# A change to a kernel

A Trainium2 kernel in raw Bass. Each change is traced through the code before it is run; then its result is given, and at the end why.

## The inputs

The reference program's inputs, by name, type and shape:

~~~text
x: float32 [4, 1024, 256]
ctx_768: float32 [4, 77, 192]
L0_attn_wq: float32 [256, 256]
L0_attn_wk: float32 [256, 256]
L0_attn_wv: float32 [256, 256]
L0_attn_wo: float32 [256, 256]
L0_xattn_Wq: float32 [256, 1024]
L0_xattn_Wk: float32 [192, 1024]
L0_xattn_Wv: float32 [192, 1024]
L0_xattn_Wo: float32 [1024, 256]
L0_xattn_bo: float32 [256]
L0_ffn_Wr: float32 [256, 8]
L0_ffn_br: float32 [8]
L0_ffn_W1: float32 [8, 256, 1024]
L0_ffn_b1: float32 [8, 1024]
L0_ffn_W2: float32 [8, 1024, 256]
L0_ffn_b2: float32 [8, 256]
~~~

## The kernel

This version passes the check below. Parts that the changes do not touch are left out, as marked.

~~~python
from contextlib import ExitStack
# ... lines 2 to 7 stand in the diff
ACT = mybir.ActivationFunctionType
AX = mybir.AxisListType.X
P = 128
EPS = 1e-5
NORM_MIN = 64.0
DENOM_MIN = 1e-6
def decoder_layer(nc, x, ctx_in, wq, wk, wv, wo, Wq, Wk, Wv, Wo, bo, Wr, br, W1, b1, W2, b2, out):
    B, N, C = x.shape
    H = 16
    D = C // H
    S = 32
    NK, CE = ctx_in.shape[1:]
    CEH = CE // 2
    INNER = Wq.shape[1]
    E, _, FF = W1.shape
    T = N // P
    CT = C // P
    G = H // 4
    QW = 512
    QH = N // QW
    QUADS = G * QH * T
    HP = H // 2
    FT = FF // P
    NKEY = H * NK
    PT = -(-NKEY // P)
    LAST = NKEY - (PT - 1) * P
    ctx = ExitStack()
    with ctx:
# ... lines 36 to 84 stand in the diff
        rstd = sb("rstd", [P, T])
# ... lines 86 to 93 stand in the diff
        xsum = sb("xsum", [P, CT])
        route_s = sb("route_s", [1, E])
        route_m = sb("route_m", [1, 8])
        route_i = sb("route_i", [1, 8], U32)
# ... lines 98 to 116 stand in the diff
            dve_step=1, batch_done=4,
# ... lines 118 to 126 stand in the diff
        def after(eng, name, n):
            assert 0 < n <= PER[name]
            eng.wait_ge(sem[name], n)
        def batch_end(eng):
# ... lines 131 to 140 stand in the diff
            for i, w in enumerate((wq, wk, wv)):
                sp.dma_start(w_nat[:, i], w.rearrange("(c p) i -> p c i", p=P)).then_inc(once["weights"], 16)
            sp.wait_ge(once["setup"], 1)
            for c in range(CT):
                for g in range(G):
                    sp.dma_start(wo_pad[:, c, g, :, 0:D], wo[c * P:(c + 1) * P, g * 4 * D:(g + 1) * 4 * D]
# ... lines 147 to 167 stand in the diff
                sp.dma_start(b1_rows[:, :], b1[bass.ds(e, 1)].rearrange("a (f p) -> (a f) p", p=P)).then_inc(sem["w_in"], 16)
                sp.dma_start(b2_sb[:, :], b2[bass.ds(e, 1)].to_broadcast([P, C])).then_inc(sem["w_in"], 16)
                sp.dma_start(W2_sb, W2[bass.ds(e, 1)].rearrange("a (f p) o -> p (a f) o", p=P)).then_inc(sem["w_in"], 16)
                for half in range(2):
                    t0 = half * T // 2
                    after(sp, "y_res", t0 + T // 2)
                    sp.dma_start(out[bass.ds(b, 1)].rearrange("a (t p) c -> p (a t) c", p=P)[:, t0:t0 + T // 2],
                                 x_res[:, t0:t0 + T // 2, :]).then_inc(sem["stored"], 16)
# ... lines 176 to 183 left out
        def _(pool):
            done = [0]
            def setup(ins):
                done[0] += 1
                ins.then_inc(once["setup"], 1)
                pool.wait_ge(once["setup"], done[0])
            setup(pool.memset(wo_pad, 0.0))
# ... lines 191 to 196 stand in the diff
                                     pattern=[[-S, 4], [0, S]], channel_multiplier=1))
# ... lines 198 to 215 stand in the diff
                for q in range(QUADS):
                    after(pool, "z_out", q + 1)
                    zt = root[:, q % NBUF, 2 * QW:4 * QW]
                    pool.tensor_tensor(zt, zt, zt, ALU.mult).then_inc(sem["z_sq"], 1)
                after(pool, "xhat", 2 * T)
                pool.tensor_tensor(x_res[:, :, :], x_res[:, :, :],
                                   bo_sb[:, None, :].to_broadcast([P, T, C]), ALU.add).then_inc(sem["bo_added"], 1)
# ... lines 223 to 228 left out
        def _(act):
# ... lines 230 to 233 left out
            for i in range(2):
                act.wait_ge(once["wtr"], 4 + i)
                act.activation(woT[:, 2 * i:2 * i + 2, :], PS[:, 3 + i, :].rearrange("p (g o) -> p g o", g=2),
                               ACT.Copy).then_inc(once["wtr_out"], 1)
            for i in range(4):
# ... lines 239 to 244 stand in the diff
                    act.activation(std[:, :], meanvar[:, :, 1], ACT.Sqrt, bias=EPS).then_inc(sem["std"], 1)
                def xT_out(i, t):
                    after(act, "tr", i * T + t + 1)
                    act.activation(xT[:, :, t * P:(t + 1) * P], PS[:, t % 2, 0:C].rearrange("p (c n) -> p c n", c=CT),
                                   ACT.Copy).then_inc(sem["xt"], 1)
                layer_norm_std(0)
                xT_out(0, 0)
                for t in range(T):
# ... lines 253 to 257 left out
                    src = PS[:, 2 + t % 2, :]
# ... lines 259 to 266 stand in the diff
                    after(act, "trq", f + 1)
                    act.activation(qT[:, g, half * 512:(half + 1) * 512], PS[:, f % 2, :], ACT.Copy
                                   ).then_inc(sem["q_ready"], 1)
# ... lines 270 to 281 left out
                for q in range(QUADS):
                    square(q)
# ... lines 284 to 305 stand in the diff
                def p_out(t, i):
                    n = min(4, PT - 4 * i)
                    after(act, "ptr", 3 * t + i + 1)
                    act.activation(pT[:, t % 2, 4 * i:4 * i + n, :],
                                   PS[:, 4 + (3 * t + i) % 2, 0:n * P].rearrange("p (i q) -> p i q", i=n), ACT.Copy
# ... lines 311 to 332 left out
                                   bias=b1_sb[:, f // 2:f // 2 + 1]).then_inc(sem["h_out"], 1)
# ... lines 334 to 339 stand in the diff
                    steps[0] += 1
                    ins.then_inc(sem["dve_step"], 1)
                    after(dve, "dve_step", steps[0])
                def tile_stats(src, t):
# ... lines 344 to 359 left out
                after(dve, "x_in", 16)
                for t in range(T - 1):
                    tile_stats(x_raw, t)
                step(tile_stats(x_raw, T - 1))
# ... lines 364 to 396 stand in the diff
                                      ).then_inc(sem["g_ready"], 1)
# ... lines 398 to 411 stand in the diff
                        after(dve, "pv", q - NBUF + 1)
# ... lines 413 to 430 stand in the diff
                                      ).then_inc(sem["o_res"], 1)
# ... lines 432 to 456 left out
                for t in range(T):
                    after(dve, "xsc", t + 1)
# ... lines 459 to 466 stand in the diff
                                      pmax[:, t % 2, :].rearrange("p (c h) -> p c h", c=4)[:, :, :, None]
                                      .to_broadcast([P, 4, 4, NK]), ALU.subtract).then_inc(sem["shifted"], 1)
# ... lines 469 to 487 left out
        def _(pe):
# ... lines 489 to 496 left out
            for i in range(2):
                for g in (2 * i, 2 * i + 1):
                    for o in range(CT):
                        last = pe.transpose(PS[:, 3 + i, (g % 2) * C + o * P:(g % 2) * C + (o + 1) * P],
                                            wo_pad[:, o, g].rearrange("p j s -> p (j s)"), ident[:, :])
                last.then_inc(once["wtr"], 1)
            for i in range(4):
                if i == 3:
                    pe.wait_ge(once["wtr_out"], 1)
                for h in (2 * i, 2 * i + 1):
                    for c in range(CT):
# ... lines 508 to 514 stand in the diff
                    if i * T + t >= 2:
                        after(pe, "xt", i * T + t - 1)
                    for c in range(CT):
                        last = pe.transpose(PS[:, t % 2, c * P:(c + 1) * P], x_hat[:, t, c * P:(c + 1) * P], ident[:, :])
                    last.then_inc(sem["tr"], 1)
                transpose_x(0, 0)
                for t in range(T):
# ... lines 522 to 532 left out
                    for c in range(CT):
                        last = pe.matmul(PS[:, 4 + t % 2, 0:C], xT[:, c, t * P:(t + 1) * P], wqkvT[:, c, 2 * C:3 * C],
                                         start=(c == 0), stop=(c == CT - 1))
                    last.then_inc(sem["v"], 1)
                after(pe, "nlow", 1)
                pe.transpose(PS[0:1, 6, 0:P], norm_low[:, :], ident[:, :]).then_inc(sem["nlowT"], 1)
                after(pe, "xt", T)
# ... lines 540 to 593 stand in the diff
                    for j in range(4):
                        mm = pe.matmul(acc[j * S:(j + 1) * S, :], v_aug[:, kt, 4 * g + j, :],
                                       root[:, q % NBUF, j * QW:(j + 1) * QW], start=False, stop=(kt == T - 1),
                                       skip_group_check=True)
                    mm.then_inc(sem["pv"], 1)
# ... lines 599 to 652 stand in the diff
                        after(pe, "o_res", t - 1)
                    for g in range(G):
# ... lines 655 to 661 stand in the diff
                def x_scores(t):
                    if t >= 1:
                        after(pe, "shifted", t)
# ... lines 665 to 671 stand in the diff
                    after(pe, "xnorm", t + 1)
                    for i in range(3):
                        if 3 * t + i >= 2:
                            after(pe, "pt_out", 3 * t + i - 1)
                        for k in range(4 * i, min(4 * i + 4, PT)):
                            n = P if k < PT - 1 else LAST
                            last = pe.transpose(PS[0:n, 4 + (3 * t + i) % 2, (k % 4) * P:(k % 4 + 1) * P],
                                                prob[:, t % 3, k * P:k * P + n], ident[:, :])
# ... lines 680 to 686 stand in the diff
                    for k in range(PT):
                        n = P if k < PT - 1 else LAST
                        last = pe.matmul(PS[:, 6 + t % 2, 0:C], pT[0:n, t % 2, k, :], Nb[0:n, k, :],
# ... lines 690 to 695 stand in the diff
# ... lines 696 to 741 left out
    for i, (shape, dtype) in enumerate(_OUTS):
# ... lines 743 to 747 left out
~~~

## The check

Each version is built for the chip and then run in the instruction-level simulator with its race detector on. The run must end, and the outputs must be finite and agree with the reference within bounds. A version can fail by a data race, a semaphore race, a deadlock, NaN or inf, wrong values, a read of memory that it has not written, or a refusal by the build. The simulator fills memory that was never written with NaN and refuses most reads of bytes that still belong to an earlier tile.

## Change 1, to the kernel above

~~~diff
--- before.py
+++ after.py
@@ -2,6 +2,7 @@
 import concourse.bass as bass
 from concourse import mybir
 F32 = mybir.dt.float32
+BF16 = mybir.dt.bfloat16
 I32 = mybir.dt.int32
 U32 = mybir.dt.uint32
 ALU = mybir.AluOpType
@@ -36,49 +37,61 @@
         def sb(name, shape, dt=F32):
             return ctx.enter_context(nc.sbuf_tensor(name, shape, dt))
         ident = sb("ident", [P, P])
+        ident16 = sb("ident16", [P, P], BF16)
         wqkvT = sb("wqkvT", [P, CT, 3 * C])
         woT = sb("woT", [P, G, C])
-        WqT = sb("WqT", [P, HP, C])
-        Wk_sb = sb("Wk_sb", [CEH, 2, INNER])
-        Wv_sb = sb("Wv_sb", [CEH, 2, INNER])
-        Wo_sb = sb("Wo_sb", [P, HP, C])
         Wr_sb = sb("Wr_sb", [P, CT, E])
         br_sb = sb("br_sb", [1, E])
         bo_sb = sb("bo_sb", [P, C])
         neg_block = sb("neg_block", [P, P])
         den_pick = sb("den_pick", [P, P])
-        row_mask = sb("row_mask", [P, 1])
         x_raw = sb("x_raw", [P, T, C])
         x_res = sb("x_res", [P, T, C])
         x_hat = sb("x_hat", [P, T, C])
         xT = sb("xT", [P, CT, N])
         arena_a = sb("arena_a", [P, T * 2 * H * S])
-        feat = arena_a[:, :].rearrange("p (t h s) -> p t h s", t=T, h=2 * H)
+        feat = arena_a[:, :].rearrange("p (w g t j s) -> p w g t j s", w=2, g=G, t=T, j=4)
         m_w = CT * NKEY
-        Mb = arena_a[:, 0:m_w].rearrange("p (c h k) -> p c h k", c=CT, h=H)
+        Mb = arena_a[:, 0:m_w].rearrange("p (c k) -> p c k", c=CT)
         Nb = arena_a[:, m_w:m_w + PT * C].rearrange("p (i o) -> p i o", i=PT)
         pT = arena_a[:, m_w + PT * C:m_w + PT * C + 2 * PT * P].rearrange("p (b i q) -> p b i q", b=2, i=PT)
         v_aug = sb("v_aug", [P, T, H, S])
+        NF, NS = D + 2, 6
+        KR = NS * NF
         arena_b = sb("arena_b", [P, 2 * G * N])
+        arena_s = sb("arena_s", [P, 7680])
         qT = arena_b[:, 0:G * N].rearrange("p (g n) -> p g n", g=G)
-        kT = arena_b[:, G * N:2 * G * N].rearrange("p (g n) -> p g n", g=G)
+        opT = (arena_b[:, G * N:2 * G * N].bitcast(BF16).rearrange("p (w j n) -> p w j n", w=2, j=4),
+               arena_s[:, 0:G * N].bitcast(BF16).rearrange("p (w j n) -> p w j n", w=2, j=4))
+        n_parts = 2 * T * 4 * KR // 2
+        parts = arena_s[:, G * N:G * N + n_parts].bitcast(BF16).rearrange(
+            "p (w x s f) -> p w x s f", w=2, x=T * 4, s=NS)
+        rest = sb("rest", [P, 2, T * 4, NF])
         hT = arena_b[:, :].rearrange("p (f n) -> p f n", f=FT)
         oT = sb("oT", [P, G, N])
         NBUF = 3
         arena_t = sb("arena_t", [P, NBUF * 4 * QW])
         root = arena_t[:, :].rearrange("p (b j q) -> p b (j q)", b=NBUF, j=4)
         sq = arena_t[:, 0:2 * 2 * C].rearrange("p (b c) -> p b c", b=2)
-        kx = arena_t[:, 0:HP * NK].rearrange("p (h k) -> p h k", h=HP)
-        vx = arena_t[:, HP * NK:2 * HP * NK].rearrange("p (h k) -> p h k", h=HP)
-        n_rows = arena_t[0:NK, 2 * HP * NK:2 * HP * NK + H * C].rearrange("p (h o) -> p h o", h=H)
+        Wq_nat = arena_a[:, 0:CT * INNER].rearrange("p (c i) -> p c i", c=CT)
+        Wk_sb = arena_a[0:CEH, 2048:4096].rearrange("p (c i) -> p c i", c=2)
+        Wv_sb = arena_a[0:CEH, 4096:6144].rearrange("p (c i) -> p c i", c=2)
+        Wo_sb = arena_a[:, 6144:8192].rearrange("p (h o) -> p h o", h=HP)
+        w_nat = arena_b[:, 0:3 * CT * C].rearrange("p (w c i) -> p w c i", w=3, c=CT)
+        wo_pad = arena_b[:, 2048:2048 + CT * G * P].rearrange("p (c g j s) -> p c g j s", c=CT, g=G, j=4)
+        WqT = arena_b[:, 4096:4096 + HP * C].rearrange("p (h c) -> p h c", h=HP)
+        ctxT = arena_b[0:CEH, 6144:6144 + 2 * B * NK].rearrange("p (c b k) -> p c b k", c=2, b=B)
+        ctx_sb = arena_b[0:NK, 3072:3072 + B * CE].rearrange("p (b c) -> p b c", b=B)
+        kx = arena_t[:, 0:HP * B * NK].rearrange("p (h b k) -> p h b k", h=HP, b=B)
+        vx = arena_t[:, HP * B * NK:2 * HP * B * NK].rearrange("p (h b k) -> p h b k", h=HP, b=B)
         prob = arena_t[:, 0:3 * NKEY].rearrange("p (b k) -> p b k", b=3)
         W1_sb = arena_t[:, 0:CT * FF].rearrange("p (c f) -> p c f", c=CT)
         W2_sb = arena_t[:, CT * FF:CT * FF + FT * C].rearrange("p (f o) -> p f o", f=FT)
         Gm = sb("Gm", [P, G, P])
-        norms = sb("norms", [P, T, 2 * H])
-        one_minus = sb("one_minus", [P, T, 2 * H])
-        inv = sb("inv", [P, T, 2 * H])
-        recip_den = sb("recip_den", [P, QW])
+        norms = sb("norms", [P, 2, G, T, 4])
+        one_minus = sb("one_minus", [P, 2, G, T, 4])
+        inv = sb("inv", [P, 2, G, T, 4])
+        recip_den = x_hat[:, 0:QW // C, :].rearrange("p t c -> p (t c)")
         stats = sb("stats", [P, T, 6])
         meanvar = sb("meanvar", [P, T, 2])
         std = sb("std", [P, T])
@@ -86,8 +99,6 @@
         norm_low = sb("norm_low", [P, 1])
         low1 = sb("low1", [1, 1])
         fast_flag = sb("fast_flag", [1, 1], I32)
-        ctx_sb = sb("ctx_sb", [NK, CE])
-        ctxT = sb("ctxT", [CEH, 2, NK])
         pmax = sb("pmax", [P, 2, H])
         psumr = sb("psumr", [P, 2, H])
         pinv = sb("pinv", [P, 2, H])
@@ -98,19 +109,23 @@
         b1_rows = sb("b1_rows", [FT, P])
         b1_sb = sb("b1_sb", [P, FT])
         b2_sb = sb("b2_sb", [P, C])
-        n_dram = nc.dram_tensor("n_rows_dram", (NKEY, C), F32, kind="Internal").ap()
+        n_dram = nc.dram_tensor("n_rows_dram", (B, NKEY, C), F32, kind="Internal").ap()
+        m_dram = nc.dram_tensor("m_cols_dram", (B, C, NKEY), F32, kind="Internal").ap()
+        n_stage = [oT[0:NK, :, :].rearrange("p g n -> p (g n)").rearrange("p (h o) -> p h o", h=H),
+                   arena_s[0:NK, 0:H * C].rearrange("p (h o) -> p h o", h=H)]
+        m_stage = arena_s[:, 0:B * NKEY].rearrange("p (b h k) -> p b h k", b=B, h=H)
+        SETS = (("n", 0, 0), ("m", 0, 1), ("n", 1, 0), ("m", 1, 1), ("n", 2, 0), ("n", 3, 1))
         PS = ctx.enter_context(nc.psum_tensor("PS", [P, 8, 512], F32))
         PER = dict(
-            x_in=16, ctx_loaded=16, presets=4,
+            x_in=16, presets=4,
             stats=3, std=3, xhat=3 * T, tr=3 * T, xt=3 * T,
             qk=T, v=T, squares=T, qk_out=T, norm=T, v_out=T,
             nlow=1, nlowT=1, flag=1, scaled=2,
-            trq=2 * G, trk=2 * G, q_ready=2 * G, k_ready=2 * G, gmat=G, g_ready=G,
+            trq=2 * G, q_ready=2 * G, gmat=G, g_ready=G, split=G * 4, tr6=8 * G, op_ready=8 * G,
             sc_act=QUADS, sc_dve=QUADS, squared=QUADS, z_out=QUADS, z_sq=QUADS, rooted=QUADS, pv=QUADS,
-            acc_out=G * QH, den=G * QH, rden=G * QH, o_ready=G * QH,
+            acc_out=G * QH, den=G * QH, rden=2 * G * QH, o_ready=G * QH,
             oproj=T, o_res=T,
-            ctx_tr=1, ctx_t=1, kxp=2, vxp=2, kx_out=2, vx_out=2, mprod=8, m_out=8, nprod=HP, n_out=HP,
-            n_stored=16, n_in=32, bo_added=1,
+            mn_in=48, bo_added=1,
             xsc=T, xmax=T, shifted=T, xexp=T, xsum=T, xinv=T, xnorm=T, ptr=3 * T, pt_out=3 * T, xo=T, x_res=T,
             xs=1, rsc=1, route=1, w_in=64, b1_tr=1, b1_out=1, b2_added=1,
             h_prod=2 * FT, h_out=2 * FT, y=T, y_res=T, stored=32,
@@ -118,9 +133,9 @@
         )
         sem = {k: ctx.enter_context(nc.semaphore("s_" + k)) for k in PER}
         once = {k: ctx.enter_context(nc.semaphore("s_" + k)) for k in
-                ("weights", "setup", "wtr", "wtr_out")}
-        SETUP_STEPS = 17
-        PER["dve_step"] = 3 * (T + 2) + 3 + 6 + 3
+                ("weights", "setup", "wtr", "wtr_out", "kvx", "kvx_out", "mn", "m_out", "n_out", "mn_stored")}
+        SETUP_STEPS = 13
+        PER["dve_step"] = 3 * (T + 2) + 3 + 6 + 3 + 5 * G
         go, gone = (ctx.enter_context(nc.semaphore("s_" + k)) for k in ("go", "gone"))
         first, last_sem = sem["x_in"].num, sem["batch_done"].num
         assert last_sem - first == len(sem) - 1
@@ -131,10 +146,7 @@
             eng.drain().then_inc(sem["batch_done"], 1)
             eng.wait_ge(go, 1)
             eng.sem_inc(gone, 1)
-        w_nat = arena_b[:, 0:4 * CT * C].rearrange("p (w c i) -> p w c i", w=4, c=CT)
-        wo_pad = arena_b[:, 4 * CT * C:4 * CT * C + CT * G * P].rearrange("p (c g j s) -> p c g j s", c=CT, g=G, j=4)
-        Wq_nat = arena_a[:, 0:CT * INNER].rearrange("p (c i) -> p c i", c=CT)
-        N_WEIGHT_DMAS = 3 + CT * G + 1 + 2 + 1 + 3
+        N_WEIGHT_DMAS = 3 + CT * G + 1 + 2 + 1 + 3 + 1
         block = ctx.enter_context(nc.Block())
         @block.sync
         def _(sp):
@@ -147,21 +159,34 @@
                                  .rearrange("p (j d) -> p j d", j=4)).then_inc(once["weights"], 16)
             sp.dma_start(Wq_nat, Wq.rearrange("(c p) i -> p c i", p=P)).then_inc(once["weights"], 16)
             for dst, w in ((Wk_sb, Wk), (Wv_sb, Wv)):
-                sp.dma_start(dst[:, :, :], w.rearrange("(c p) i -> p c i", p=CEH)).then_inc(once["weights"], 16)
-            sp.dma_start(Wo_sb[:, :, :], Wo.rearrange("(h p) o -> p h o", p=P)).then_inc(once["weights"], 16)
+                sp.dma_start(dst, w.rearrange("(c p) i -> p c i", p=CEH)).then_inc(once["weights"], 16)
+            sp.dma_start(Wo_sb, Wo.rearrange("(h p) o -> p h o", p=P)).then_inc(once["weights"], 16)
             sp.dma_start(Wr_sb[:, :, :], Wr.rearrange("(c p) e -> p c e", p=P)).then_inc(once["weights"], 16)
             sp.dma_start(br_sb[:, :], br.rearrange("(a e) -> a e", a=1)).then_inc(once["weights"], 16)
             sp.dma_start(bo_sb[:, :], bo.rearrange("(a c) -> a c", a=1).to_broadcast([P, C])).then_inc(once["weights"], 16)
+            sp.dma_start(ctx_sb, ctx_in.rearrange("b k c -> k b c")).then_inc(once["weights"], 16)
+            done_n, done_m = 0, 0
+            for kind, i, st in SETS:
+                if kind == "n":
+                    done_n += H // 2
+                    sp.wait_ge(once["n_out"], done_n)
+                    sp.dma_start(n_dram[i].rearrange("(h k) o -> k h o", h=H), n_stage[st]).then_inc(once["mn_stored"], 16)
+                else:
+                    done_m += H
+                    sp.wait_ge(once["m_out"], done_m)
+                    sp.dma_start(m_dram[:, i * P:(i + 1) * P, :].rearrange("b p k -> p b k"),
+                                 m_stage.rearrange("p b h k -> p b (h k)")).then_inc(once["mn_stored"], 16)
+            sp.wait_ge(once["mn_stored"], 16 * len(SETS))
             with sp.Fori(0, B) as b:
                 sp.dma_start(x_raw[:, :, :], x[bass.ds(b, 1)].rearrange("a (t p) c -> p (a t) c", p=P)
                              ).then_inc(sem["x_in"], 16)
-                sp.dma_start(ctx_sb[:, :], ctx_in[bass.ds(b, 1)].rearrange("a k c -> (a k) c")).then_inc(sem["ctx_loaded"], 16)
-                after(sp, "n_out", HP)
-                sp.dma_start(n_dram.rearrange("(h k) o -> k h o", h=H), n_rows).then_inc(sem["n_stored"], 16)
-                after(sp, "n_stored", 16)
-                sp.dma_start(Nb[:, 0:PT - 1, :], n_dram[0:(PT - 1) * P, :].rearrange("(i p) o -> p i o", p=P)
-                             ).then_inc(sem["n_in"], 16)
-                sp.dma_start(Nb[0:LAST, PT - 1, :], n_dram[(PT - 1) * P:NKEY, :]).then_inc(sem["n_in"], 16)
+                after(sp, "split", 4 * G)
+                after(sp, "gmat", G)
+                sp.dma_start(Mb, m_dram[bass.ds(b, 1)].rearrange("a (c p) k -> p (a c) k", p=P)).then_inc(sem["mn_in"], 16)
+                sp.dma_start(Nb[:, 0:PT - 1, :], n_dram[bass.ds(b, 1), 0:(PT - 1) * P, :]
+                             .rearrange("a (i p) o -> p (a i) o", p=P)).then_inc(sem["mn_in"], 16)
+                sp.dma_start(Nb[0:LAST, PT - 1, :], n_dram[bass.ds(b, 1), (PT - 1) * P:NKEY, :]
+                             .rearrange("a p o -> (a p) o")).then_inc(sem["mn_in"], 16)
                 after(sp, "route", 1)
                 e = sp.value_load(route_i[0:1, 0:1], min_val=0, max_val=E - 1)
                 sp.dma_start(W1_sb, W1[bass.ds(e, 1)].rearrange("a (c p) f -> p (a c) f", p=P)).then_inc(sem["w_in"], 16)
@@ -191,6 +216,7 @@
             setup(pool.memset(ident[:, :], 0.0))
             setup(pool.affine_select(out=ident[:, :], in_=ident[:, :], compare_op=ALU.not_equal, fill=1.0,
                                      base=0, pattern=[[-1, P]], channel_multiplier=1))
+            setup(pool.tensor_copy(ident16[:, :], ident[:, :]))
             setup(pool.memset(den_pick[:, :], 0.0))
             pick = den_pick[:, :].rearrange("p (j m) -> p j m", j=4)
             setup(pool.affine_select(out=pick, in_=pick, compare_op=ALU.not_equal, fill=1.0, base=-D,
@@ -198,18 +224,16 @@
             setup(pool.memset(neg_block[:, :], 0.0))
             for j in range(4):
                 setup(pool.memset(neg_block[j * S:(j + 1) * S, j * S:(j + 1) * S], -1.0))
-            setup(pool.memset(row_mask[:, :], 1.0))
-            for j in range(4):
-                setup(pool.affine_select(out=row_mask[:, :], in_=row_mask[:, :], compare_op=ALU.not_equal, fill=0.0,
-                                         base=-(j * S + D + 2), pattern=[[0, 1]], channel_multiplier=1))
             setup(pool.memset(v_aug[:, :, :, D:S].rearrange("p t h s -> p (t h) s"), 0.0))
             setup(pool.memset(v_aug[:, :, :, D:D + 1].rearrange("p t h s -> p (t h) s"), 1.0))
             assert done[0] == SETUP_STEPS
-            pool.wait_ge(once["wtr_out"], 9)
+            pool.wait_ge(once["m_out"], 2 * H)
+            pool.wait_ge(once["n_out"], B * H // 2)
             with pool.Fori(0, B) as b:
-                presets = ((feat[:, :, :, D + 3:S].rearrange("p t h s -> p (t h) s"), 0.0),
-                           (feat[:, :, :, D + 2:D + 3].rearrange("p t h s -> p (t h) s"), 1.0),
-                           (feat[:, :, 0:H, D + 1:D + 2], 1.0), (feat[:, :, H:2 * H, D:D + 1], 2.0))
+                flat = feat.rearrange("p w g t j s -> p (w g t j) s")
+                half = flat.shape[1] // 2
+                presets = ((flat[:, :, D + 3:S], 0.0), (flat[:, :, D + 2:D + 3], 1.0),
+                           (flat[:, 0:half, D + 1:D + 2], 1.0), (flat[:, half:2 * half, D:D + 1], 2.0))
                 for i, (places, value) in enumerate(presets):
                     pool.memset(places, value).then_inc(sem["presets"], 1)
                     after(pool, "presets", i + 1)
@@ -239,6 +263,28 @@
                 act.wait_ge(once["wtr"], 6 + i)
                 act.activation(WqT[:, 2 * i:2 * i + 2, :], PS[:, (5 + i) % 8, :].rearrange("p (g o) -> p g o", g=2),
                                ACT.Copy).then_inc(once["wtr_out"], 1)
+            for c in range(2):
+                act.wait_ge(once["wtr"], 10 + c)
+                act.activation(ctxT[:, c], PS[0:CEH, 1 + c, 0:B * NK].rearrange("p (b k) -> p b k", b=B), ACT.Copy
+                               ).then_inc(once["wtr_out"], 1)
+            for i in range(2 * HP):
+                act.wait_ge(once["kvx"], i + 1)
+                act.activation((kx, vx)[i // HP][:, i % HP], PS[:, i % 4, 0:B * NK].rearrange("p (b k) -> p b k", b=B),
+                               ACT.Copy).then_inc(once["kvx_out"], 1)
+            at, stored = 0, 0
+            for n, (kind, i, st) in enumerate(SETS):
+                if kind == "m":
+                    at += H
+                    continue
+                if n >= 2:
+                    act.wait_ge(once["mn_stored"], 16 * (n - 1))
+                for k in range(H // 2):
+                    at += 1
+                    act.wait_ge(once["mn"], at)
+                    heads = 4 * (k // 2) + k % 2
+                    act.activation(n_stage[st][:, heads:heads + 3:2, :],
+                                   PS[0:NK, 4 + k % 4, :].rearrange("p (h o) -> p h o", h=2), ACT.Copy
+                                   ).then_inc(once["n_out"], 1)
             with act.Fori(0, B) as b:
                 def layer_norm_std(i):
                     after(act, "stats", i + 1)
@@ -259,8 +305,8 @@
                     act.activation(sq[:, t % 2, :], src, ACT.Square).then_inc(sem["squares"], 1)
                     if t == 0:
                         after(act, "presets", 4)
-                    act.activation(feat[:, t, 0:H, 0:D], src[:, 0:C].rearrange("p (h d) -> p h d", h=H), ACT.Copy)
-                    act.activation(feat[:, t, H:2 * H, 0:D], src[:, C:2 * C].rearrange("p (h d) -> p h d", h=H),
+                    act.activation(feat[:, 0, :, t, :, 0:D], src[:, 0:C].rearrange("p (g j d) -> p g j d", g=G, j=4), ACT.Copy)
+                    act.activation(feat[:, 1, :, t, :, 0:D], src[:, C:2 * C].rearrange("p (g j d) -> p g j d", g=G, j=4),
                                    ACT.Copy, scale=-4.0).then_inc(sem["qk_out"], 1)
                 for f in range(2 * G):
                     half, g = f // G, f % G
@@ -284,22 +330,6 @@
                     if q >= 1:
                         take_root(q - 1)
                 take_root(QUADS - 1)
-                after(act, "ctx_tr", 1)
-                act.activation(ctxT[:, :, :], PS[0:CEH, 0, 0:2 * NK].rearrange("p (c k) -> p c k", c=2), ACT.Copy
-                               ).then_inc(sem["ctx_t"], 1)
-                for i in range(2):
-                    after(act, "kxp", i + 1)
-                    act.activation(kx[:, 4 * i:4 * i + 4, :], PS[:, 1 + i, 0:4 * NK].rearrange("p (h k) -> p h k", h=4),
-                                   ACT.Copy).then_inc(sem["kx_out"], 1)
-                for i in range(2):
-                    after(act, "vxp", i + 1)
-                    act.activation(vx[:, 4 * i:4 * i + 4, :], PS[:, 3 + i, 0:4 * NK].rearrange("p (h k) -> p h k", h=4),
-                                   ACT.Copy).then_inc(sem["vx_out"], 1)
-                for i in range(HP):
-                    after(act, "nprod", i + 1)
-                    act.activation(n_rows[:, 4 * (i // 2) + i % 2:4 * (i // 2) + i % 2 + 3:2, :],
-                                   PS[0:NK, 2 * (i // 2 % 2) + i % 2, :].rearrange("p (h o) -> p h o", h=2), ACT.Copy
-                                   ).then_inc(sem["n_out"], 1)
                 layer_norm_std(1)
                 for t in range(T):
                     xT_out(1, t)
@@ -334,6 +364,18 @@
                 batch_end(act)
         @block.vector
         def _(dve):
+            at = 0
+            for n, (kind, i, st) in enumerate(SETS):
+                if kind == "n":
+                    at += H // 2
+                    continue
+                if n >= 2:
+                    dve.wait_ge(once["mn_stored"], 16 * (n - 1))
+                for k in range(H):
+                    at += 1
+                    dve.wait_ge(once["mn"], at)
+                    dve.tensor_scalar(m_stage[:, :, k, :], PS[:, k % 4, 0:B * NK].rearrange("p (b k) -> p b k", b=B),
+                                      float(INNER // H) ** -0.5, None, ALU.mult).then_inc(once["m_out"], 1)
             with dve.Fori(0, B) as b:
                 steps = [0]
                 def step(ins):
@@ -364,33 +406,67 @@
                 layer_norm(0, x_raw)
                 for t in range(T):
                     after(dve, "squares", t + 1)
-                    dve.tensor_reduce(norms[:, t, :], sq[:, t % 2, :].rearrange("p (h d) -> p h d", d=D), AX, ALU.add
+                    dve.tensor_reduce(norms[:, :, :, t, :].rearrange("p w g j -> p (w g) j"),
+                                      sq[:, t % 2, :].rearrange("p (h j d) -> p h j d", j=4, d=D), AX, ALU.add
                                       ).then_inc(sem["norm"], 1)
                     after(dve, "v", t + 1)
                     dve.tensor_copy(v_aug[:, t, :, 0:D], PS[:, 4 + t % 2, 0:C].rearrange("p (h d) -> p h d", h=H)
                                     ).then_inc(sem["v_out"], 1)
                 after(dve, "norm", T)
-                dve.tensor_reduce(norm_low[:, :], norms[:, :, :].rearrange("p t h -> p (t h)"), AX, ALU.min
+                norms_flat, om_flat, inv_flat = (a[:, :, :, :, :].rearrange("p w g t j -> p (w g t j)")
+                                                 for a in (norms, one_minus, inv))
+                half_n = T * H
+                flat = feat.rearrange("p w g t j s -> p (w g t j) s")
+                dve.tensor_reduce(norm_low[:, :], norms_flat, AX, ALU.min
                                   ).then_inc(sem["nlow"], 1)
-                step(dve.tensor_scalar(one_minus[:, :, :], norms[:, :, :], -1.0, 1.0, ALU.mult, ALU.add))
-                step(dve.reciprocal(inv[:, :, :], one_minus[:, :, :]))
+                step(dve.tensor_scalar(om_flat, norms_flat, -1.0, 1.0, ALU.mult, ALU.add))
+                step(dve.reciprocal(inv_flat, om_flat))
                 after(dve, "presets", 4)
-                dve.tensor_copy(feat[:, :, 0:H, D], norms[:, :, 0:H])
-                step(dve.tensor_scalar(feat[:, :, H:2 * H, D + 1], norms[:, :, H:2 * H], 2.0, None, ALU.mult))
+                dve.tensor_copy(flat[:, 0:half_n, D], norms_flat[:, 0:half_n])
+                step(dve.tensor_scalar(flat[:, half_n:2 * half_n, D + 1], norms_flat[:, half_n:2 * half_n], 2.0, None, ALU.mult))
                 after(dve, "nlowT", 1)
                 step(dve.tensor_reduce(low1[:, :], PS[0:1, 6, 0:P], AX, ALU.min))
                 dve.tensor_scalar(fast_flag[:, :], low1[:, :], NORM_MIN, None, ALU.is_ge).then_inc(sem["flag"], 1)
                 after(dve, "qk_out", T)
-                for half in range(2):
-                    part = feat[:, half * T // 2:(half + 1) * T // 2, :, 0:D + 2].rearrange("p t h s -> p (t h) s")
-                    r = inv[:, half * T // 2:(half + 1) * T // 2, :].rearrange("p t h -> p (t h)")
-                    dve.tensor_tensor(part, part, r[:, :, None].to_broadcast([P, T // 2 * 2 * H, D + 2]), ALU.mult
-                                      ).then_inc(sem["scaled"], 1)
-                for f in range(2 * G):
-                    half, g = f // G, f % G
-                    after(dve, "trk", f + 1)
-                    dve.tensor_scalar(kT[:, g, half * 512:(half + 1) * 512], PS[:, 2 + f % 2, :], row_mask[:, 0:1],
-                                      None, ALU.mult).then_inc(sem["k_ready"], 1)
+                for w in range(2):
+                    part = flat[:, w * half_n:(w + 1) * half_n, 0:NF]
+                    dve.tensor_tensor(part, part, inv_flat[:, w * half_n:(w + 1) * half_n, None]
+                                      .to_broadcast([P, half_n, NF]), ALU.mult).then_inc(sem["scaled"], 1)
+                after(dve, "scaled", 2)
+                def group(g):
+                    return feat[:, :, g, :, :, 0:NF].rearrange("p w t j s -> p w (t j) s")
+                def high_q(g):
+                    f = group(g)[:, 0]
+                    dve.tensor_copy(parts[:, 0, :, 0:4:3, :], f[:, :, None, :].to_broadcast([P, T * 4, 2, NF])
+                                    ).then_inc(sem["dve_step"], 1)
+                    dve.tensor_copy(parts[:, 0, :, 5, :], f).then_inc(sem["dve_step"], 1)
+                    steps[0] += 2
+                def high_k(g):
+                    f = group(g)[:, 1]
+                    step(dve.tensor_copy(parts[:, 1, :, 0:3, :], f[:, :, None, :].to_broadcast([P, T * 4, 3, NF])))
+                def less_high(g):
+                    step(dve.tensor_tensor(rest[:, :, :, :], group(g), parts[:, :, :, 0, :], ALU.subtract))
+                def middle(g):
+                    dve.tensor_copy(parts[:, 0, :, 1:5:3, :], rest[:, 0, :, None, :].to_broadcast([P, T * 4, 2, NF])
+                                    ).then_inc(sem["split"], 1)
+                    dve.tensor_copy(parts[:, 1, :, 3:5, :], rest[:, 1, :, None, :].to_broadcast([P, T * 4, 2, NF])
+                                    ).then_inc(sem["split"], 1)
+                    after(dve, "split", 4 * g + 2)
+                def low(g):
+                    for w, m, l in ((0, 1, 2), (1, 3, 5)):
+                        dve.tensor_tensor(parts[:, w, :, l, :], rest[:, w], parts[:, w, :, m, :], ALU.subtract
+                                          ).then_inc(sem["split"], 1)
+                def operand_out(g, e):
+                    after(dve, "tr6", 8 * g + e + 1)
+                    dve.tensor_copy(opT[g % 2][0:KR, e // 4, e % 4, :], PS[0:KR, 7, :].bitcast(BF16)
+                                    ).then_inc(sem["op_ready"], 1)
+                high_q(0)
+                high_k(0)
+                less_high(0)
+                middle(0)
+                low(0)
+                for e in range(8):
+                    operand_out(0, e)
                 for g in range(G):
                     after(dve, "gmat", g + 1)
                     dve.tensor_tensor(Gm[:, g, :], PS[:, 4 + g % 2, 0:P], neg_block[:, :], ALU.mult
@@ -398,14 +474,17 @@
                 def acc_out(i):
                     g, qh = i // QH, i % QH
                     after(dve, "pv", T * (i + 1))
-                    dve.tensor_copy(oT[:, g, qh * QW:(qh + 1) * QW], PS[:, 6 + i % 2, :]).then_inc(sem["acc_out"], 1)
+                    dve.tensor_copy(oT[:, g, qh * QW:(qh + 1) * QW], PS[:, 6, :]).then_inc(sem["acc_out"], 1)
+                def recip(i, part):
+                    if part == 0:
+                        after(dve, "den", i + 1)
+                    cols = slice(part * QW // 2, (part + 1) * QW // 2)
+                    dve.reciprocal(recip_den[:, cols], PS[:, 7, cols]).then_inc(sem["rden"], 1)
                 def normalise(i):
                     g, qh = i // QH, i % QH
-                    after(dve, "den", i + 1)
-                    dve.reciprocal(recip_den[:, :], PS[:, 6 + i % 2, :]).then_inc(sem["rden"], 1)
-                    after(dve, "rden", i + 1)
+                    after(dve, "rden", 2 * i + 2)
                     part = oT[:, g, qh * QW:(qh + 1) * QW]
-                    dve.tensor_tensor(part, part, recip_den[:, :], ALU.mult).then_inc(sem["o_ready"], 1)
+                    dve.tensor_tensor(part, part, recip_den, ALU.mult).then_inc(sem["o_ready"], 1)
                 for q in range(QUADS):
                     after(dve, "sc_dve", q + 1)
                     if q >= NBUF:
@@ -413,18 +492,29 @@
                     dve.tensor_scalar(root[:, q % NBUF, 2 * QW:4 * QW],
                                       PS[:, 4:6, :].rearrange("p j q -> p (j q)"), 0.0, 1.0, ALU.max, ALU.add
                                       ).then_inc(sem["z_out"], 1)
-                    if q >= T and q % T == 3:
+                    at, g = q % (QH * T), q // (QH * T)
+                    prev = g * QH - 2
+                    if q >= T and q % T == 1:
                         acc_out(q // T - 1)
-                    if q >= T and q % T == 5:
-                        normalise(q // T - 1)
-                acc_out(G * QH - 1)
-                normalise(G * QH - 1)
-                for i in range(8):
-                    c, odd, hh = i // 4, i // 2 % 2, i % 2
-                    after(dve, "mprod", i + 1)
-                    dve.tensor_scalar(Mb[:, c, 8 * hh + odd:8 * hh + odd + 7:2, :],
-                                      PS[:, i, 0:4 * NK].rearrange("p (h k) -> p h k", h=4),
-                                      float(INNER // H) ** -0.5, None, ALU.mult).then_inc(sem["m_out"], 1)
+                    if g:
+                        if at in (0, 1):
+                            recip(prev, at)
+                        if at in (3, 4):
+                            recip(prev + 1, at - 3)
+                        if at in (2, 5):
+                            normalise(prev + (at == 5))
+                    if g + 1 < G:
+                        for when, make in ((2, high_q), (5, high_k), (6, less_high), (7, middle), (7, low)):
+                            if at == when:
+                                make(g + 1)
+                        if at >= 8:
+                            operand_out(g + 1, at - 8)
+                for i in (G * QH - 2, G * QH - 1):
+                    if i % 2:
+                        acc_out(i)
+                    recip(i, 0)
+                    recip(i, 1)
+                    normalise(i)
                 for t in range(T):
                     after(dve, "oproj", t + 1)
                     dve.tensor_tensor(x_res[:, t, :], PS[:, 4 + t % 2, 0:C], x_raw[:, t, :], ALU.add
@@ -459,8 +549,6 @@
                     dve.tensor_reduce(pmax[:, t % 2, :].rearrange("p (c h) -> p c h", c=4), sc(t), AX, ALU.max
                                       ).then_inc(sem["xmax"], 1)
                     after(dve, "xmax", t + 1)
-                    if t == 0:
-                        after(dve, "n_stored", 16)
                     if t >= 3:
                         after(dve, "ptr", 3 * (t - 2))
                     dve.tensor_tensor(prob[:, t % 3, :].rearrange("p (c h k) -> p c h k", c=4, h=4), sc(t),
@@ -508,7 +596,47 @@
                         last = pe.transpose(PS[:, (5 + i) % 8, (h % 2) * C + c * P:(h % 2) * C + (c + 1) * P],
                                             Wq_nat[:, c, h * P:(h + 1) * P], ident[:, :])
                 last.then_inc(once["wtr"], 1)
-            pe.wait_ge(once["wtr_out"], 9)
+            pe.wait_ge(once["wtr_out"], 3)
+            for c in range(2):
+                for b in range(B):
+                    last = pe.transpose(PS[0:CEH, 1 + c, b * NK:(b + 1) * NK], ctx_sb[:, b, c * CEH:(c + 1) * CEH],
+                                        ident[0:NK, 0:NK])
+                last.then_inc(once["wtr"], 1)
+            pe.wait_ge(once["wtr_out"], 11)
+            for i in range(2 * HP):
+                if i >= 4:
+                    pe.wait_ge(once["kvx_out"], i - 3)
+                w, hp = (Wk_sb, Wv_sb)[i // HP], i % HP
+                for c in range(2):
+                    last = pe.matmul(PS[:, i % 4, 0:B * NK], w[:, c, hp * P:(hp + 1) * P],
+                                     ctxT[:, c].rearrange("p b k -> p (b k)"), start=(c == 0), stop=(c == 1))
+                last.then_inc(once["kvx"], 1)
+            pe.wait_ge(once["kvx_out"], 2 * HP)
+            n_done, m_done = 0, 0
+            for kind, i, st in SETS:
+                if kind == "n":
+                    for k in range(H // 2):
+                        if n_done >= 4:
+                            pe.wait_ge(once["n_out"], n_done - 3)
+                        odd = k % 2
+                        for h in range(2):
+                            hp = 2 * (k // 2) + h
+                            last = pe.matmul(PS[0:NK, 4 + k % 4, h * C:(h + 1) * C],
+                                             vx[64 * odd:64 * odd + 64, hp, i, :], Wo_sb[64 * odd:64 * odd + 64, hp, :],
+                                             start=True, stop=True)
+                        last.then_inc(once["mn"], 1)
+                        n_done += 1
+                else:
+                    for h in range(H):
+                        if m_done >= 4:
+                            pe.wait_ge(once["m_out"], m_done - 3)
+                        odd = h % 2
+                        pe.matmul(PS[:, h % 4, 0:B * NK], WqT[64 * odd:64 * odd + 64, h // 2, i * P:(i + 1) * P],
+                                  kx[64 * odd:64 * odd + 64, h // 2].rearrange("p b k -> p (b k)"),
+                                  start=True, stop=True).then_inc(once["mn"], 1)
+                        m_done += 1
+            pe.wait_ge(once["m_out"], 2 * H)
+            pe.wait_ge(once["n_out"], B * H // 2)
             with pe.Fori(0, B) as b:
                 def transpose_x(i, t):
                     after(pe, "xhat", i * T + t + 1)
@@ -540,54 +668,62 @@
                 after(pe, "qk_out", T)
                 for f in range(2 * G):
                     half, g = f // G, f % G
-                    if g == 0:
-                        after(pe, "scaled", half + 1)
+                    if f == 0:
+                        after(pe, "scaled", 1)
                     if f >= 2:
                         after(pe, "q_ready", f - 1)
                     for i in range(T // 2):
                         last = pe.transpose(PS[:, f % 2, i * P:(i + 1) * P],
-                                            feat[:, half * T // 2 + i, 4 * g:4 * g + 4, :].rearrange("p h s -> p (h s)"),
-                                            ident[:, :])
+                                            feat[:, 0, g, half * T // 2 + i].rearrange("p j s -> p (j s)"), ident[:, :])
                     last.then_inc(sem["trq"], 1)
-                    if f >= 2:
-                        after(pe, "k_ready", f - 1)
-                    for i in range(T // 2):
-                        last = pe.transpose(PS[:, 2 + f % 2, i * P:(i + 1) * P],
-                                            feat[:, half * T // 2 + i, H + 4 * g:H + 4 * g + 4, :]
-                                            .rearrange("p h s -> p (h s)"), ident[:, :])
-                    last.then_inc(sem["trk"], 1)
                 after(pe, "v_out", T)
+                after(pe, "scaled", 2)
                 for g in range(G):
                     if g >= 2:
                         after(pe, "g_ready", g - 1)
                     for t in range(T):
                         last = pe.matmul(PS[:, 4 + g % 2, 0:P],
-                                         feat[:, t, H + 4 * g:H + 4 * g + 4, :].rearrange("p h s -> p (h s)"),
+                                         feat[:, 1, g, t].rearrange("p j s -> p (j s)"),
                                          v_aug[:, t, 4 * g:4 * g + 4, :].rearrange("p h s -> p (h s)"),
                                          start=(t == 0), stop=(t == T - 1))
                     last.then_inc(sem["gmat"], 1)
+                def turn_operand(g, e):
+                    if e == 0:
+                        after(pe, "split", 4 * g + 4)
+                    if g or e:
+                        after(pe, "op_ready", 8 * g + e)
+                    if g > 1 and e == 0:
+                        after(pe, "rden", 4 * (g - 1))
+                    for t in range(T):
+                        last = pe.transpose(PS[0:KR, 7, :].bitcast(BF16)[:, t * P:(t + 1) * P],
+                                            parts[:, e // 4, 4 * t + e % 4].rearrange("p s f -> p (s f)"), ident16[:, :])
+                    last.then_inc(sem["tr6"], 1)
+                after(pe, "flag", 1)
+                for e in range(8):
+                    turn_operand(0, e)
                 after(pe, "q_ready", 2 * G)
-                after(pe, "k_ready", 2 * G)
                 after(pe, "g_ready", G)
                 def scores(q):
                     g, qh, kt = q // (QH * T), q // T % QH, q % T
                     if q >= 2:
                         after(pe, "squared", q - 1)
+                    if q % (QH * T) == 0:
+                        after(pe, "op_ready", 8 * (g + 1))
                     for j in range(4):
                         if j == 2 and q >= 1:
                             after(pe, "z_out", q)
                         bank = 2 * (q % 2) + j if j < 2 else 2 + j
-                        mm = pe.matmul(PS[:, bank, :], kT[j * S:(j + 1) * S, g, kt * P:(kt + 1) * P],
-                                       qT[j * S:(j + 1) * S, g, qh * QW:(qh + 1) * QW], start=True, stop=True)
+                        mm = pe.matmul(PS[:, bank, :], opT[g % 2][0:KR, 1, j, kt * P:(kt + 1) * P],
+                                       opT[g % 2][0:KR, 0, j, qh * QW:(qh + 1) * QW], start=True, stop=True)
                         if j % 2:
                             mm.then_inc(sem["sc_act" if j == 1 else "sc_dve"], 1)
                 def weigh(q):
                     g, qh, kt = q // (QH * T), q // T % QH, q % T
                     i = q // T
-                    acc = PS[:, 6 + i % 2, :]
+                    acc = PS[:, 6, :]
                     if kt == 0:
-                        if i >= 2:
-                            after(pe, "rden", i - 1)
+                        if i >= 1:
+                            after(pe, "acc_out", i)
                         pe.matmul(acc, Gm[:, g, :], qT[:, g, qh * QW:(qh + 1) * QW], start=True, stop=False,
                                   skip_group_check=True)
                     after(pe, "rooted", q + 1)
@@ -599,54 +735,25 @@
                 def denominators(i):
                     g, qh = i // QH, i % QH
                     after(pe, "acc_out", i + 1)
-                    pe.matmul(PS[:, 6 + i % 2, :], den_pick[:, :], oT[:, g, qh * QW:(qh + 1) * QW],
+                    if i:
+                        after(pe, "rden", 2 * i)
+                    after(pe, "op_ready", 8 * min(G, i // QH + 2))
+                    pe.matmul(PS[:, 7, :], den_pick[:, :], oT[:, g, qh * QW:(qh + 1) * QW],
                               start=True, stop=True).then_inc(sem["den"], 1)
                 for q in range(QUADS + 2):
                     if q < QUADS:
                         scores(q)
                     if q >= 2:
                         weigh(q - 2)
-                    if q > T and q % T == 4:
-                        denominators(q // T - 1)
+                    at, gq = q % (QH * T), q // (QH * T)
+                    if 0 < gq < G and at in (0, 3):
+                        denominators(gq * QH - 2 + (at == 3))
+                    if gq + 1 < G and at >= 8:
+                        turn_operand(gq + 1, at - 8)
+                denominators(G * QH - 2)
                 denominators(G * QH - 1)
                 after(pe, "squared", QUADS)
-                after(pe, "ctx_loaded", 16)
-                for c in range(2):
-                    last = pe.transpose(PS[0:CEH, 0, c * NK:(c + 1) * NK], ctx_sb[:, c * CEH:(c + 1) * CEH],
-                                        ident[0:NK, 0:NK])
-                last.then_inc(sem["ctx_tr"], 1)
-                after(pe, "ctx_t", 1)
                 after(pe, "z_out", QUADS)
-                for w, bank0, name in ((Wk_sb, 1, "kxp"), (Wv_sb, 3, "vxp")):
-                    for i in range(2):
-                        for h in range(4):
-                            for c in range(2):
-                                last = pe.matmul(PS[:, bank0 + i, h * NK:(h + 1) * NK],
-                                                 w[:, c, (4 * i + h) * P:(4 * i + h + 1) * P], ctxT[:, c, :],
-                                                 start=(c == 0), stop=(c == 1))
-                        last.then_inc(sem[name], 1)
-                after(pe, "kx_out", 2)
-                after(pe, "vx_out", 2)
-                after(pe, "rden", G * QH)
-                for i in range(8):
-                    c, odd, hh = i // 4, i // 2 % 2, i % 2
-                    for h in range(4):
-                        hp = 4 * hh + h
-                        last = pe.matmul(PS[:, i, h * NK:(h + 1) * NK],
-                                         WqT[64 * odd:64 * odd + 64, hp, c * P:(c + 1) * P],
-                                         kx[64 * odd:64 * odd + 64, hp, :], start=True, stop=True)
-                    last.then_inc(sem["mprod"], 1)
-                after(pe, "m_out", 8)
-                for i in range(HP):
-                    odd, bank = i % 2, 2 * (i // 2 % 2) + i % 2
-                    if i >= 4:
-                        after(pe, "n_out", i - 3)
-                    for h in range(2):
-                        hp = 2 * (i // 2) + h
-                        last = pe.matmul(PS[0:NK, bank, h * C:(h + 1) * C],
-                                         vx[64 * odd:64 * odd + 64, hp, :], Wo_sb[64 * odd:64 * odd + 64, hp, :],
-                                         start=True, stop=True)
-                    last.then_inc(sem["nprod"], 1)
                 after(pe, "o_ready", G * QH)
                 for t in range(T):
                     if t >= 2:
@@ -655,7 +762,6 @@
                         last = pe.matmul(PS[:, 4 + t % 2, 0:C], oT[:, g, t * P:(t + 1) * P], woT[:, g, :],
                                          start=(g == 0), stop=(g == G - 1))
                     last.then_inc(sem["oproj"], 1)
-                after(pe, "n_out", HP)
                 for t in range(T):
                     transpose_x(1, t)
                 after(pe, "xt", 2 * T)
@@ -665,7 +771,7 @@
                     for i in range(4):
                         for c in range(CT):
                             last = pe.matmul(PS[:, i, 0:4 * NK], xT[:, c, t * P:(t + 1) * P],
-                                             Mb[:, c, 4 * i:4 * i + 4, :].rearrange("p h k -> p (h k)"),
+                                             Mb[:, c, 4 * i * NK:4 * (i + 1) * NK],
                                              start=(c == 0), stop=(c == CT - 1))
                     last.then_inc(sem["xsc"], 1)
                 def x_turn(t):
@@ -680,7 +786,7 @@
                         last.then_inc(sem["ptr"], 1)
                 def x_weigh(t):
                     if t == 0:
-                        after(pe, "n_in", 32)
+                        after(pe, "mn_in", 48)
                     after(pe, "pt_out", 3 * t + 3)
                     if t >= 2:
                         after(pe, "x_res", t - 1)
@@ -690,6 +796,8 @@
                                          start=(k == 0), stop=(k == PT - 1))
                     last.then_inc(sem["xo"], 1)
                 after(pe, "o_res", T)
+                after(pe, "mn_in", 48)
+                after(pe, "o_ready", G * QH)
                 for t in range(T + 1):
                     if t < T:
                         x_scores(t)
~~~

### Trace

1. Hunks in order, with sizes implied by the constants: H=16, G=4, C=256, D=16, N=1024, T=8, QH=2, QUADS=64, B=4. NK is taken as 77, which fits `ptr=3 * T`.
- Constants and buffers: adds BF16, `ident16`, `arena_s`, `rest`, `parts` and `opT`. The cross-attention weights, ctx and stages now alias `arena_a`/`arena_b`/`arena_t`/`arena_s`/`oT`, and `recip_den` aliases `x_hat`.
- Semaphores: adds `split`, `tr6`, `op_ready`, `mn_in` and the once-only `kvx`, `mn`, `m_out`, `n_out`, `mn_stored`. Removes `trk`, `k_ready` and the per-batch cross products.
- SP: stores six SETS to DRAM before the loop, then loads Mb and Nb per batch.
- Pool: makes `ident16`, drops `row_mask`, rewrites the presets for the new feat layout.
- Act: setup evacuations of ctxT, kx, vx and the n sets; new feat layout; per-batch cross copies removed.
- DVE: evacuates the m sets, splits features into three bf16 terms, evacuates bank 7, reschedules `acc_out`, `recip` and `normalise`.
- PE: setup products, bf16 transposes into bank 7, 108-row score matmuls, accumulators in bank 6 only.

2. SBUF space, bytes per partition with small tiles at 32. ident through den_pick is 13152 (E taken as 8). Four x buffers give 45920, arena_a 78688, v_aug 95072, arena_b 127840, arena_s 158560, rest 163168, oT 179552, arena_t 204128, Gm 206176, three norm buffers 209248. Statistics and softmax scraps give 210176, and b1_rows, b1_sb and b2_sb give 211744. The Trainium skill's SBUF page gives about 208 KiB usable, about 212,800, so about 1,100 bytes remain.

3. Aliases. `parts` needs 2·8·4·108/2 = 3456 words at 4096, ending at 7552 of 7680. `m_stage` needs 4·1232 = 4928. In arena_b: w_nat 0–1536, wo_pad 2048–3072, ctx_sb from 3072 (4·CE ≤ 1024 since CEH ≤ 128), WqT 4096–6144, ctxT from 6144. No two overlap. Loop reuse of arena_a is gated by `pool.wait_ge(once["m_out"], 2 * H)` and the matching `n_out` wait.

4. Weight count: 3+8+1+2+1+3+1 = 19, matching the 19 DMAs. `wtr_out` reaches 3+2+4+2 = 11, matching `pe.wait_ge(once["wtr_out"], 11)`, taking three from the left-out wqkv lines as the old total of 9 implies.

5. Setup products. The n sets use banks 4–7 and the m sets banks 0–3. `mn` counts 8, 24, 32, 48, 56, 64, and both readers advance `at` past the other kind. For k=7, `heads` = 13 and slice 13:16:2 gives heads 13 and 15. PE uses hp 6 and 7 with odd=1, also heads 13 and 15, so the mapping agrees.

6. Can a wait on `mn_stored` be met by the wrong DMA? Act at n=2 waits for 16 before rewriting `n_stage[0]`. SP may have issued the stores of sets 0 and 1 with no `mn_stored` wait between them, because set 1's store waits only on `m_out`. The skill's DMA page warns that with two DMAs in flight on one semaphore, the later one's early engine increments can fill the earlier one's count. So 16 can be reached while set 0 is still being read. The same holds for `dve.wait_ge(once["mn_stored"], 16 * (n - 1))` at n=3. This is a possible semaphore race; it depends on store 0 still being in flight when store 1 starts. The final wait, 96, is a full total.

7. Batch start. Feat is ordered w, g, t, j, s; half is 128 rows, equal to T*H, so the preset and norm halves agree. `scaled` 1 covers all q rows and `scaled` 2 the k rows. PE waits for 1 before the q transposes and 2 before gmat.

8. Split. q slots hold h,m,l,h,m,h and k slots h,h,h,m,m,l, giving products hh, mh, lh, hm, mm, hl. `less_high` has three free dimensions, the same number as the passing prob subtraction. `step` after `high_k` waits for all copies, and `after(dve, "split", 4 * g + 2)` precedes `low`. For g=0, `split` ends at 4, which meets `turn_operand(0, 0)`.

9. bf16 transposes: 8 blocks of 128 two-byte columns fill 2048 bytes, exactly bank 7, on 108 partitions. Count and starts are even, so the skill's PSUM page on two-byte transposes is met.

10. Order of DVE and PE around the first operand. After `low(0)`, DVE runs `for e in range(8): operand_out(0, e)`, whose first line is `after(dve, "tr6", 8 * g + e + 1)`, a wait for 1. Only after all eight does it reach `for g in range(G): after(dve, "gmat", g + 1)`, whose product carries `.then_inc(sem["g_ready"], 1)`.

11. PE order: q transposes, `after(pe, "v_out", T)`, `after(pe, "scaled", 2)`, then the gmat loop. Trips g=0 and g=1 run and `gmat` becomes 2. Trip g=2 executes `after(pe, "g_ready", g - 1)`, a wait for 1. The turns come after that loop: `after(pe, "flag", 1)`, then `for e in range(8): turn_operand(0, e)`. `tr6` is incremented only inside `turn_operand`.

12. Can either wait be met elsewhere? `g_ready` rises only in the DVE gmat loop, which follows all eight `operand_out(0, e)`. `tr6` rises only on PE, after gmat trip 3. At this point `g_ready`=0 and `tr6`=0: DVE waits for `tr6` ≥ 1, PE waits for `g_ready` ≥ 1. G = H // 4 = 4, so trip g=2 always exists. The old text had no such cycle: its trk transposes stood ahead of the gmat loop on PE, and DVE's k_ready copies waited only for those. The cycle closes in the first batch on every schedule.

13. Remaining places. At q=16, `denominators(0)` needs `acc_out` 1 (DVE at q=9) and `op_ready` 16 (q=15). `acc_out(1)` at q=17 needs `pv` 16, from weigh(15) in the same PE trip. `turn_operand(2, 0)` at q=24 needs `rden` 4, complete at q=20. In the tail, den(7) needs `rden` 14, from recip(6). These close, but are never reached. SP's Mb load waits for `split` 16 and `gmat` 4, so it protects feat and would also stay blocked.

14. Ranking. The `mn_stored` waits stand earlier in the program but go wrong only if two stores overlap unfavourably. The DVE–PE cycle on `tr6` and `g_ready` holds on every schedule of batch 0, so the forecast is a hang there, with the shared store semaphore as the main alternative.

Verdict before the run: it deadlocks (chance of passing: 3 in 100).

### Result

The version failed with a semaphore race.

~~~text
SemaphoreRace: SP (I-75) increments semaphore 173:s_mn_stored from 16 to 32 and is not ordered after Activation (I-409)'s wait for it >= 16, which can be met by SP (I-73) (incremented it to 16) and also by this update: on hardware the wait may pass after either.
~~~

## Trying a fix

Step 6 found it: I-73 stores set 0, I-75 set 1, and Activation's wait for 16 guards `n_stage[0]`. SP must wait for each store before issuing the next; that also covers the vector engine's wait. Steps 10 to 12 found a second fault, the `tr6`/`g_ready` cycle, mended too.

~~~diff
--- before.py
+++ after.py
@@ -167,5 +167,7 @@
             sp.dma_start(ctx_sb, ctx_in.rearrange("b k c -> k b c")).then_inc(once["weights"], 16)
             done_n, done_m = 0, 0
-            for kind, i, st in SETS:
+            for n, (kind, i, st) in enumerate(SETS):
+                if n:
+                    sp.wait_ge(once["mn_stored"], 16 * n)
                 if kind == "n":
                     done_n += H // 2
@@ -466,10 +468,10 @@
                 middle(0)
                 low(0)
-                for e in range(8):
-                    operand_out(0, e)
                 for g in range(G):
                     after(dve, "gmat", g + 1)
                     dve.tensor_tensor(Gm[:, g, :], PS[:, 4 + g % 2, 0:P], neg_block[:, :], ALU.mult
                                       ).then_inc(sem["g_ready"], 1)
+                for e in range(8):
+                    operand_out(0, e)
                 def acc_out(i):
                     g, qh = i // QH, i % QH
~~~

Each store's increment now comes after all increments that earlier waits on `mn_stored` count, so both stage guards are exact; no store depends on a later one. With the gmat copies ahead of `operand_out(0, e)`, PE gets `g_ready` before its first turn, whose `split` 4 is already posted. Bank 7's handovers and later counts close on paper. The batch loop has not run yet, so a hidden race or a numerical fault remains the main risk. Chance of passing: 77 in 100.

The patched version failed with a data race.

~~~text
RaceCondition: Single-core race (core 0)
WRITE(x_hat) without proper synchronization with prior op READ(x_hat) which is DVE instruction #142, but this WRITE is only synchronized with DVE instructions through #141.
Prior Instruction I-1346 : DVE TensorTensor wait:S[s_rden]>=2 out=[dt.float32@oT_set:[[4096, 128], [1, 512]]] in=[dt.float32@oT_set:[[4096, 128], [1, 512]], dt.float32@x_hat_set:[[2048, 128], [1, 512]]] op=AluOpType.mult  update:S[s_o_ready]++1
Current Instruction I-1353 : DVE Reciprocal wait:S[s_den]>=2 out=[dt.float32@x_hat_set:[[2048, 128], [1, 256]]] in=[dt.float32@PS_set+3584:[[4096, 128], [1, 256]]]  update:S[s_rden]++1
~~~

### A second try, on top of the first

The run shows both first faults gone; a race they hid now appears. `normalise(0)`, I-1346, reads `recip_den`, which the change laid in `x_hat`, and posts `o_ready` 1. `recip(1, 0)`, I-1353, rewrites columns 0 to 255 of it and waits only for `den` 2. PE may post that once `acc_out` 2 and `rden` 2 stand, and both precede I-1346 on the vector engine: hence "through #141". The rescheduling set it off, as `denominators(1)` no longer trails the product. The rewrite must wait for its own engine's earlier read: `o_ready` of at least i before `recip(i, 0)`. One line inside `recip` covers the loop and the tail, and part 1 follows in order. `rest` and `parts` are already ordered through `split` and `tr6`.

~~~diff
--- before.py
+++ after.py
@@ -480,4 +480,6 @@
                 def recip(i, part):
                     if part == 0:
+                        if i:
+                            after(dve, "o_ready", i)
                         after(dve, "den", i + 1)
                     cols = slice(part * QW // 2, (part + 1) * QW // 2)
~~~

`normalise(i - 1)` always stands before `recip(i, 0)` in the vector engine's program and raises `o_ready` to i, so the wait closes the race without a cycle. The counts run from 1 to 7, within the 8 allowed. `layer_norm(1)` rewrites `x_hat` only behind `oproj`, which follows `o_ready` 8. Later groups, the cross-attention phase and the numerical bounds are still unrun, so another race or a wrong value is the risk left. Chance of passing: 77 in 100.

The patched version passed the check.

The pass confirms that the three faults mended over both tries no longer stop the check; the patched version was not run on a chip. No run tested the `gmat` move alone. The last patch cures the rewrite, but it adds two lines, not "One line". Nor are `acc_out` 2 and `rden` 2 enough for `den` 2: `scores(19)` first waits for `z_out` 19, which the vector engine posts in the trip of `normalise(0)`, just before it. That `layer_norm(1)` rewrites `x_hat` only behind `oproj` rests on lines that are left out. The first try gives up overlap between consecutive stores on different stages, and its "SP must wait" is too strict: by the rule below, one semaphore for each stage would also do.

## Why change 1 failed

The message gives the first half of the rule, and the first try's SP wait uses the second: an update that can also meet a wait for a partial total has to be ordered after that wait, or after the increments that the wait counted. Before the change a batch had one set store, and its readers waited for that store's full total.

A second rule governs `recip_den`: a rewrite needs an order after the last read, also between two compute instructions of the vector engine, since the check does not take program order for them. Formerly `denominators(i)` waited for `acc_out(i)`, which followed `normalise(i - 1)` on the vector engine; the change puts `acc_out(1)` one trip ahead of `normalise(0)`.

A chip could be harmed: the Trainium skill's DMA page says that two DMAs in flight on one semaphore can fill each other's count, so Activation could overwrite `n_stage[0]` while set 0 is still being read. This harm was not run. Whether a chip would be harmed by the rewrite of `recip_den` was not tested either: its read and its rewrite stand in program order on one engine.

The trace in hindsight. Step 6 found the first fault. Step 14 went wrong: it set the waits aside as faults that "go wrong only if two stores overlap unfavourably" and put the hang of batch 0 first. It assumed, as the remark in step 6 that the race "depends on store 0 still being in flight when store 1 starts" already did, that the race shows only under unlucky timing. The check's race detector tests ordering, and the text before the run lists "a semaphore race" as a failure. The code showed the order too: the SETS loops stand before `with sp.Fori(0, B) as b:` and the hang lies inside that loop, so setup is met first.

Steps 10 to 12 hold on the printed code, but no run shows this hang. The patched version does not have it, because the `gmat` loop now precedes `operand_out(0, e)`.

Step 13 missed the race on `recip_den`. Its "These close" asks whether each wait can be met, not whether each rewrite is ordered after the last read.

To carry over. When several updates share a semaphore and an engine waits for a partial total, check that each later increment is ordered after that wait or after the increments it counted; a detector of ordering reports a missing order whatever the timing, and setup code is met before a hang in the loop. After moving code, check each rewrite of a buffer against its last read, even on one engine.
